# A change to a kernel

A Trainium2 kernel in Tile. Each change is traced through the code before it is run; then its result is given, and at the end why.

## The reference

~~~python
import numpy as np
import jax
import jax.numpy as jnp
def _softmax(x, axis=-1):
    return jax.nn.softmax(x, axis=axis)
def _gelu(x):
    return jax.nn.gelu(x, approximate=True)
def _silu(x):
    return jax.nn.silu(x)
def _sigmoid(x):
    return jax.nn.sigmoid(x)
def _layernorm(x, axis=-1, eps=1e-05):
    m = jnp.mean(x, axis=axis, keepdims=True)
    v = jnp.var(x, axis=axis, keepdims=True)
    return (x - m) / jnp.sqrt(v + eps)
def _scatter_add(tgt, idx, src, axis=0):
    return tgt.at[idx].add(src)
def _segment_sum(src, seg, n):
    return jax.ops.segment_sum(src, seg, n)
kernel_name = 'mk_adaln_d1_jaxref_r4_66d669'
def setup_inputs(seed: int=0):
    np.random.seed(seed)
    _w = jnp.asarray
    def _L0_attn_setup():
        import jax, jax.numpy as jnp
        import numpy as np
        H = 16
        E = 256
        D = E // H
        M = 256
        EPS = 1e-12
        key = jax.random.key(seed)
        ks = jax.random.split(key, 12)
        s = 0.02
        B, S = (8, 256)
        return {'hidden_states': jax.random.normal(ks[0], (B, S, E), jnp.float32), 'Wq': jax.random.normal(ks[1], (E, E), jnp.float32) * s, 'bq': jnp.zeros((E,), jnp.float32), 'Wk': jax.random.normal(ks[2], (E, E), jnp.float32) * s, 'bk': jnp.zeros((E,), jnp.float32), 'Wv': jax.random.normal(ks[3], (E, E), jnp.float32) * s, 'bv': jnp.zeros((E,), jnp.float32), 'dist_emb': jax.random.normal(ks[4], (2 * M - 1, D), jnp.float32) * s, 'Wo': jax.random.normal(ks[5], (E, E), jnp.float32) * s, 'bo': jnp.zeros((E,), jnp.float32), 'ln_gamma': jnp.ones((E,), jnp.float32), 'ln_beta': jnp.zeros((E,), jnp.float32)}
    _L0_attn_in = _L0_attn_setup()
    def _L0_ffn_setup():
        import jax, jax.numpy as jnp
        import numpy as np
        B, T, D_IN, D_OUT = (4, 512, 256, 256)
        N_EXPERTS, N_ACTIVE = (8, 2)
        key = jax.random.key(seed)
        k1, k2, k3, k4, k5 = jax.random.split(key, 5)
        s_in = 1.0 / np.sqrt(D_IN)
        x = jax.random.normal(k1, (B, T, D_IN), dtype=jnp.float32)
        w_router = jax.random.uniform(k2, (N_EXPERTS, D_IN), jnp.float32, -s_in, s_in)
        b_router = jax.random.uniform(k3, (N_EXPERTS,), jnp.float32, -s_in, s_in)
        w_experts = jax.random.uniform(k4, (N_EXPERTS, D_OUT, D_IN), jnp.float32, -s_in, s_in)
        b_experts = jax.random.uniform(k5, (N_EXPERTS, D_OUT), jnp.float32, -s_in, s_in)
        return {'x': x, 'w_router': w_router, 'b_router': b_router, 'w_experts': w_experts, 'b_experts': b_experts}
    _L0_ffn_in = _L0_ffn_setup()
    _L0_c = _w((lambda *s: np.random.randn(*s).astype(np.float32) * 0.05)(16, 256))
    _L0_wmod = _w((lambda *s: np.random.randn(*s).astype(np.float32) * 0.05)(256, 6 * 256) * 256 ** (-0.5))
    _d = {'L0_attn_hidden_states': _L0_attn_in['hidden_states'], 'L0_attn_Wq': _L0_attn_in['Wq'], 'L0_attn_bq': _L0_attn_in['bq'], 'L0_attn_Wk': _L0_attn_in['Wk'], 'L0_attn_bk': _L0_attn_in['bk'], 'L0_attn_Wv': _L0_attn_in['Wv'], 'L0_attn_bv': _L0_attn_in['bv'], 'L0_attn_dist_emb': _L0_attn_in['dist_emb'], 'L0_attn_Wo': _L0_attn_in['Wo'], 'L0_attn_bo': _L0_attn_in['bo'], 'L0_attn_ln_gamma': _L0_attn_in['ln_gamma'], 'L0_attn_ln_beta': _L0_attn_in['ln_beta'], 'L0_ffn_w_router': _L0_ffn_in['w_router'], 'L0_ffn_b_router': _L0_ffn_in['b_router'], 'L0_ffn_w_experts': _L0_ffn_in['w_experts'], 'L0_ffn_b_experts': _L0_ffn_in['b_experts'], 'L0_c': _L0_c, 'L0_wmod': _L0_wmod}
    _x0 = _d['L0_attn_hidden_states']
    _d['L0_attn_hidden_states'] = jax.random.normal(jax.random.fold_in(jax.random.key(seed), 1), (16, 512, 256), dtype=_x0.dtype)
    del _x0
    return _d
def reference(L0_attn_hidden_states, L0_attn_Wq, L0_attn_bq, L0_attn_Wk, L0_attn_bk, L0_attn_Wv, L0_attn_bv, L0_attn_dist_emb, L0_attn_Wo, L0_attn_bo, L0_attn_ln_gamma, L0_attn_ln_beta, L0_ffn_w_router, L0_ffn_b_router, L0_ffn_w_experts, L0_ffn_b_experts, L0_c, L0_wmod):
    def _L0_attn_ref(hidden_states, Wq, bq, Wk, bk, Wv, bv, dist_emb, Wo, bo, ln_gamma, ln_beta):
        import jax, jax.numpy as jnp
        import numpy as np
        H = 16
        E = 256
        D = E // H
        M = 256
        EPS = 1e-12
        B, S, _ = hidden_states.shape
        def heads(x):
            return x.reshape(B, S, H, D).transpose(0, 2, 1, 3)
        q = heads(hidden_states @ Wq + bq)
        k = heads(hidden_states @ Wk + bk)
        v = heads(hidden_states @ Wv + bv)
        scores = jnp.einsum('bhqd,bhkd->bhqk', q, k)
        pos_l = jnp.arange(S)[:, None]
        pos_r = jnp.arange(S)[None, :]
        dist_idx = pos_l - pos_r + M - 1
        pos_emb = dist_emb[dist_idx]
        rel_q = jnp.einsum('bhld,lrd->bhlr', q, pos_emb)
        rel_k = jnp.einsum('bhrd,lrd->bhlr', k, pos_emb)
        scores = (scores + rel_q + rel_k) / jnp.sqrt(jnp.asarray(D, scores.dtype))
        probs = jax.nn.softmax(scores, axis=-1)
        ctx = jnp.einsum('bhqk,bhkd->bhqd', probs, v)
        ctx = ctx.transpose(0, 2, 1, 3).reshape(B, S, E)
        h = ctx @ Wo + bo + hidden_states
        mu = jnp.mean(h, axis=-1, keepdims=True)
        var = jnp.mean(jnp.square(h - mu), axis=-1, keepdims=True)
        out = (h - mu) * jax.lax.rsqrt(var + EPS) * ln_gamma + ln_beta
        return out
    def _L0_ffn_ref(x, w_router, b_router, w_experts, b_experts):
        import jax, jax.numpy as jnp
        import numpy as np
        B, T, D_IN, D_OUT = (4, 512, 256, 256)
        N_EXPERTS, N_ACTIVE = (8, 2)
        gamma = jax.nn.softmax(jnp.einsum('btd,ed->bte', x, w_router) + b_router, axis=-1)
        _, expert_ids = jax.lax.top_k(gamma, N_ACTIVE)
        mask = (expert_ids[..., None] == jnp.arange(N_EXPERTS)).any(axis=-2)
        y_all = jnp.einsum('btd,eod->bteo', x, w_experts) + b_experts
        y = jnp.einsum('bte,bteo->bto', mask.astype(x.dtype), y_all)
        return y
    x = L0_attn_hidden_states
    mod = (_silu(L0_c) @ L0_wmod).reshape(L0_c.shape[0], 6, 1, -1)
    sa, ca, ga, sb, cb, gb = (mod[:, 0], mod[:, 1], mod[:, 2], mod[:, 3], mod[:, 4], mod[:, 5])
    ga = (2 * (ga >= 0) - 1) * jnp.maximum(jnp.abs(ga), 0.25)
    gb = (2 * (gb >= 0) - 1) * jnp.maximum(jnp.abs(gb), 0.25)
    h = _layernorm(x, axis=-1) * (1 + ca) + sa
    x = x + ga * _L0_attn_ref(h, L0_attn_Wq, L0_attn_bq, L0_attn_Wk, L0_attn_bk, L0_attn_Wv, L0_attn_bv, L0_attn_dist_emb, L0_attn_Wo, L0_attn_bo, L0_attn_ln_gamma, L0_attn_ln_beta)
    h = _layernorm(x, axis=-1) * (1 + cb) + sb
    x = x + gb * _L0_ffn_ref(h, L0_ffn_w_router, L0_ffn_b_router, L0_ffn_w_experts, L0_ffn_b_experts)
    return x
_drawn_inputs = setup_inputs
def setup_inputs(seed=0):
    import zlib
    import numpy as np
    out = dict(_drawn_inputs(seed))
    spreads = {'L0_attn_bq': (0.0, 0.8),
     'L0_attn_bk': (0.0, 2.0),
     'L0_attn_bv': (0.0, 0.38),
     'L0_attn_bo': (0.0, 0.308),
     'L0_attn_ln_gamma': (1.0, 0.2),
     'L0_attn_ln_beta': (0.0, 0.1)}
    factors = {'L0_attn_Wq': 8.0,
     'L0_attn_Wk': 8.0,
     'L0_attn_Wv': 7.136,
     'L0_attn_dist_emb': 8.0,
     'L0_attn_Wo': 3.45,
     'L0_ffn_b_experts': 4.674}
    for name, (base, spread) in spreads.items():
        noise = np.random.default_rng([zlib.crc32(name.encode()), seed]).standard_normal(out[name].shape)
        drawn = base * np.exp(spread * noise) if base else spread * noise
        out[name] = jnp.asarray(drawn.astype(out[name].dtype))
    for name, factor in factors.items():
        out[name] = (out[name] * factor).astype(out[name].dtype)
    return out
~~~

## The kernel

This version passes the check below. Parts that the changes do not touch are left out, as marked.

~~~python
from contextlib import ExitStack
import concourse.bass as bass
import concourse.tile as tile
from concourse import mybir
from concourse.masks import make_identity
from concourse._compat import with_exitstack
F32 = mybir.dt.float32
U32 = mybir.dt.uint32
AF = mybir.ActivationFunctionType
ALU = mybir.AluOpType
AX = mybir.AxisListType
PSUM = bass.MemoryType.PSUM
DRAM = bass.MemoryType.DRAM
P = 128
E = 256
S = 512
H = 16
D = 16
NX = 8
EPS_ADA = 1e-5
EPS_ATT = 1e-12
NP = 64
HB = 8
LQ = 64
RK = 128
VW = 17
@with_exitstack
def adaln_attention_moe_kernel(
    ctx: ExitStack,
    tc: tile.TileContext,
    x: bass.AP,
    wq: bass.AP,
    bq: bass.AP,
    wk: bass.AP,
    bk: bass.AP,
    wv: bass.AP,
    bv: bass.AP,
    dist_t: bass.AP,
    dist_rt: bass.AP,
    wo: bass.AP,
    bo: bass.AP,
    gamma: bass.AP,
    beta: bass.AP,
    wr_t: bass.AP,
    br: bass.AP,
    we_t: bass.AP,
    be: bass.AP,
    c: bass.AP,
    wmod: bass.AP,
    out: bass.AP,
):
    nc = tc.nc
    NB = x.shape[0]
    NL = S // P
    NE = E // P
    PE_ENGINES = {
        mybir.EngineType.PE, mybir.EngineType.DVE, mybir.EngineType.Activation,
        mybir.EngineType.Pool, mybir.EngineType.SP,
    }
    const = ctx.enter_context(tc.tile_pool(name="const", bufs=1))
    dram = ctx.enter_context(tc.tile_pool(name="dram", bufs=1, space=DRAM))
    ident = const.tile([P, P], F32, name="ident")
    make_identity(nc, ident)
    par = const.tile([P, 2], F32, name="par")
    mhalf = const.tile([P, NL], F32, name="mhalf")
    nc.gpsimd.memset(mhalf, -0.5)
    modT = const.tile([P, 4, NE, NB], F32, name="modT")
    t_f = const.tile([P, 2, 2 * S], F32, name="t_f")
    t_r = const.tile([P, 2, 2 * S], F32, name="t_r")
# ... lines 70 to 76 stand in the diff
    h_d = [dram.tile([P, NE, S], F32, tag=f"h_{b}", name=f"h_d{b}") for b in range(NB)]
    v_d = [dram.tile([P, NL, H * VW + 16], F32, tag=f"v_{b}", name=f"v_d{b}") for b in range(NB)]
    e_d = {
        (kind, s): dram.tile([8, 2, P, 4, P], F32, tag=f"e{kind}{s}", name=f"e{kind}_d{s}")
        for kind in "qk"
        for s in range(2)
    }
    rel_d = [dram.tile([P, P, S], F32, tag=f"rel_{n}", name=f"rel_d{n}") for n in range(8)]
    with tc.tile_pool(name="setup", bufs=1) as su, tc.tile_pool(
        name="setup_ps", bufs=2, space=PSUM
    ) as sups:
        for cc in range(NE):
            for pa in range(2):
                for t in range(4):
                    row = cc * P + t * 32 + pa * D
                    nc.sync.dma_start(
                        out=wo_sb[pa * 64 + t * D : pa * 64 + (t + 1) * D, cc, :],
                        in_=wo[row : row + D, :],
                    )
        m8 = su.tile([P, 8], F32, name="m8")
        nc.gpsimd.memset(m8, 1.0)
        nc.gpsimd.affine_select(
            out=m8, in_=m8, compare_op=ALU.is_ge, fill=0.0,
            base=0, pattern=[[-16, 8]], channel_multiplier=1,
        )
        nc.gpsimd.affine_select(
            out=m8, in_=m8, compare_op=ALU.is_ge, fill=0.0,
            base=15, pattern=[[16, 8]], channel_multiplier=-1,
        )
        nc.vector.tensor_reduce(
            par, m8.rearrange("p (t a) -> p a t", a=2), AX.X, ALU.add
        )
        c_sb = su.tile([NB, E], F32, name="c_sb")
        nc.sync.dma_start(out=c_sb, in_=c)
        wm = su.tile([P, NE, 6 * E], F32, name="wm")
        nc.scalar.dma_start(out=wm, in_=wmod.rearrange("(kc p) n -> p kc n", p=P))
        gb_in = su.tile([NB, 2, E], F32, name="gb_in")
        nc.sync.dma_start(out=gb_in[:, 0, :], in_=gamma.partition_broadcast(NB))
        nc.sync.dma_start(out=gb_in[:, 1, :], in_=beta.partition_broadcast(NB))
        ext = su.tile([D, 2 * S], F32, name="ext")
        nc.sync.dma_start(out=ext[:, 0:256], in_=dist_t[:, 255:511])
        nc.sync.dma_start(out=ext[:, 256:767], in_=dist_t)
        nc.vector.tensor_copy(ext[:, 767:1024], ext[:, 766:767].to_broadcast([D, 257]))
        rev = su.tile([D, 2 * S], F32, name="rev")
        nc.scalar.dma_start(out=rev[:, 256:767], in_=dist_rt)
        nc.scalar.dma_start(out=rev[:, 767:1023], in_=dist_rt[:, 0:256])
        nc.vector.tensor_copy(rev[:, 0:256], rev[:, 256:257].to_broadcast([D, 256]))
        nc.gpsimd.memset(t_f, 0.0)
        nc.vector.memset(t_r, 0.0)
        for t in range(4):
            for i in range(2):
                rows = slice(32 * t + 16 * i, 32 * t + 16 * i + 16)
                nc.sync.dma_start(out=t_f[rows, i, i : 2 * S], in_=ext[:, 0 : 2 * S - i])
                nc.scalar.dma_start(
                    out=t_r[rows, i, i : 2 * S - 1], in_=rev[:, 0 : 2 * S - 1 - i]
                )
        sc = su.tile([NB, E], F32, name="sc")
        nc.scalar.activation(sc, c_sb, AF.Exp, scale=-1.0)
        nc.vector.tensor_scalar(sc, sc, 1.0, None, ALU.add)
        nc.vector.reciprocal(sc, sc)
        nc.vector.tensor_tensor(sc, sc, c_sb, ALU.mult)
        scT = su.tile([P, NE, NB], F32, name="scT")
        for cc in range(NE):
            pt = sups.tile([P, NB], F32, tag="sps", name=f"scT_{cc}")
            nc.tensor.transpose(pt, sc[:, cc * P : (cc + 1) * P], ident[:NB, :NB])
            nc.vector.tensor_copy(scT[:, cc, :], pt)
        pm = sups.tile([P, 4, NE, NB], F32, tag="sps", name="pm")
        for k, kind in enumerate((0, 1, 3, 4)):
            for cc in range(NE):
                col = kind * E + cc * P
# ... lines 147 to 152 left out
        for k in (1, 3):
            nc.vector.tensor_scalar(modT[:, k], modT[:, k], 1.0, None, ALU.add)
        pg = sups.tile([NB, 2, E], F32, tag="sps", name="pg")
        for k, kind in enumerate((2, 5)):
            for kc in range(NE):
                nc.tensor.matmul(
                    pg[:, k, :], scT[:, kc, :], wm[:, kc, kind * E : (kind + 1) * E],
                    start=(kc == 0), stop=(kc == NE - 1),
                )
        gates = su.tile([NB, 2, E], F32, name="gates")
        nc.vector.tensor_copy(gates, pg)
        sign = su.tile([NB, 2, E], F32, name="sign")
        nc.vector.tensor_scalar(sign, gates, 0.0, 2.0, ALU.is_ge, ALU.mult)
        nc.vector.tensor_scalar(sign, sign, -1.0, None, ALU.add)
        mag = su.tile([NB, 2, E], F32, name="mag")
        nc.vector.scalar_tensor_tensor(mag, gates, -1.0, gates, ALU.mult, ALU.max)
        nc.vector.tensor_scalar(mag, mag, 0.25, None, ALU.max)
        nc.vector.tensor_tensor(gates, mag, sign, ALU.mult)
        gm = su.tile([NB, 3, E], F32, name="gm")
        nc.vector.tensor_tensor(gm[:, 0, :], gates[:, 0, :], gb_in[:, 0, :], ALU.mult)
        nc.vector.tensor_tensor(gm[:, 1, :], gates[:, 0, :], gb_in[:, 1, :], ALU.mult)
        nc.vector.tensor_copy(gm[:, 2, :], gates[:, 1, :])
        nc.sync.dma_start(out=gates_d, in_=gm)
    ctx.enter_context(tc.manual_schedule(engines=PE_ENGINES))
    ps = ctx.enter_context(tc.tile_pool(name="ps", bufs=7, space=PSUM))
    ps_c = ctx.enter_context(tc.tile_pool(name="ps_c", bufs=1, space=PSUM))
    rblk = ctx.enter_context(tc.tile_pool(name="rblk", bufs=2))
    stp = ctx.enter_context(tc.tile_pool(name="stp", bufs=5))
    def bank(name):
        return ps.tile([P, S], F32, tag="g", name=name)
    class Rel:
        def __init__(self):
            self.qe = {}
            self.ke = {}
            self.r = {}
        @staticmethod
        def at(n):
            s, m = n // 32, n % 32
            return s, m // 8, m % 8 // 2, m % 2
        def wants(self, n):
            s, lb, rb, lh = self.at(n)
            w = []
            if rb == 0:
                w += [("q", s, lb * 2 + lh, g) for g in range(2)]
            if lh == 0:
                w += [("k", s, rb * 2 + g // 2, g % 2) for g in range(4)]
            return w
        def load(self, w):
            kind, s, o, g = w
            e = stp.tile([P, 4, P], F32, tag=f"{kind}e", name=f"{kind}e_{s}_{o}_{g}")
            nc.sync.dma_start(out=e, in_=e_d[kind, s][o, g])
            (self.qe if kind == "q" else self.ke)[(o, g)] = e
        def q_set(self, n, g):
            s, lb, rb, lh = self.at(n)
            if g == 0:
                self.r[n] = rblk.tile([P, LQ, RK], F32, tag="r", name=f"r_{n}")
            e = self.qe[(lb * 2 + lh, g // 2)]
# ... lines 210 to 216 stand in the diff
                        e[32 * t : 32 * t + 32, (g % 2) * 2 + a, :],
# ... lines 218 to 228 stand in the diff
            bs = [bank(f"pk_{n}_{g}_{t}") for t in range(4)]
            for a in range(4):
                for t in range(4):
                    rp = rb * RK + 32 * g + 8 * t + 2 * a
                    m0 = S - 1 + lb * P + lh * LQ - rp
                    nc.tensor.matmul(
                        bs[t][:, a * 128 : (a + 1) * 128],
                        e[32 * t : 32 * t + 32, a, :],
                        t_f[32 * t : 32 * t + 32, :, m0 : m0 + LQ],
                        start=True, stop=True,
                    )
            for t in range(4):
                o = 32 * g + 8 * t
                dst = self.r[n][:, :, o : o + 8]
                nc.vector.tensor_tensor(
                    dst, bs[t].rearrange("p (r l) -> p l r", r=8), dst, ALU.add
                )
        def store(self, n):
            s, lb, rb, lh = self.at(n)
            nc.scalar.dma_start(
                out=rel_d[s * 4 + lb][
                    :, lh * LQ : (lh + 1) * LQ, rb * RK : (rb + 1) * RK
                ],
                in_=self.r.pop(n),
            )
# ... lines 254 to 261 stand in the diff
            nc.sync.dma_start(out=w_sb[name], in_=w.rearrange("(kc p) n -> p kc n", p=P))
        bcol = pcon.tile([P, 3, NE], F32, name="bcol")
        for n, bias in enumerate((bq, bk, bo)):
# ... lines 265 to 272 stand in the diff
            mv = p2.tile([P, NL, 2], F32, tag="mv", name=f"mv_{b}")
            for lb in range(NL):
                nc.vector.bn_stats(stats[:, lb, :], xt[:, lb, :])
                nc.vector.bn_aggr(mv[:, lb, :], stats[:, lb, :])
            rstd = p2.tile([P, NL], F32, tag="rstd", name=f"rstd_{b}")
            sqrt_inv(rstd, mv[:, :, 1], EPS_ADA)
            for lb in range(NL):
                nc.vector.tensor_scalar(
# ... lines 281 to 287 stand in the diff
                for lb in range(NL):
                    nc.tensor.transpose(
                        pt[:, lb * P : (lb + 1) * P], xt[:, lb, cc * P : (cc + 1) * P], ident
                    )
                nc.scalar.activation(
# ... lines 293 to 305 stand in the diff
                for cc in range(NE):
                    pp = bank(f"{name}p_{b}_{cc}")
                    for kc in range(NE):
                        nc.tensor.matmul(
                            pp, w_sb[name][:, kc, cc * P : (cc + 1) * P], hT[:, kc, :],
                            start=(kc == 0), stop=(kc == NE - 1),
                        )
                    nc.scalar.activation(
                        te[:, cc, :], pp, AF.Identity, bias=bcol[:, n, cc : cc + 1]
                    )
                    nc.sync.dma_start(
                        out=dst[bb * H + cc * 8 : bb * H + cc * 8 + 8].rearrange(
                            "h d l -> (h d) l"
# ... lines 319 to 325 stand in the diff
                pp = bank(f"vp_{b}_{rb}")
                for kc in range(NE):
                    nc.tensor.matmul(
                        pp[:, 0:E], hT[:, kc, rb * P : (rb + 1) * P], w_sb["wv"][:, kc, :],
                        start=(kc == 0), stop=(kc == NE - 1),
                    )
                nc.vector.tensor_tensor(
                    v[:, rb, 0 : H * VW].rearrange("p (h d) -> p h d", d=VW)[:, :, 0:D],
                    pp[:, 0:E].rearrange("p (h d) -> p h d", d=D),
# ... lines 335 to 357 stand in the diff
                        nc.tensor.transpose(
                            pt[:, j * P : (j + 1) * P],
# ... lines 360 to 374 stand in the diff
            for g in range(4):
                rel.k_set(n, g)
# ... lines 377 to 406 stand in the diff
    u3 = ctx.enter_context(tc.tile_pool(name="u3", bufs=3))
    we_sb = fcon.tile([P, NE, NX * E], F32, name="we_sb")
    nc.sync.dma_start(out=we_sb, in_=we_t.rearrange("(kc p) n -> p kc n", p=P))
    wr_sb = fcon.tile([P, NE, NX], F32, name="wr_sb")
    nc.sync.dma_start(out=wr_sb, in_=wr_t.rearrange("(kc p) n -> p kc n", p=P))
    be_sb = fcon.tile([NX, E], F32, name="be_sb")
    nc.sync.dma_start(out=be_sb, in_=be)
    br_b = fcon.tile([P, NX], F32, name="br_b")
    nc.sync.dma_start(out=br_b, in_=br.partition_broadcast(P))
    iota8 = fcon.tile([P, NX], F32, name="iota8")
    nc.gpsimd.iota(
        iota8, pattern=[[1, NX]], base=0, channel_multiplier=0,
        allow_small_or_imprecise_dtypes=True,
    )
    def place(u):
        s, lb, bb = u // 32, u % 32 // 8, u % 8
        return s, lb, bb, s * HB + bb
    units = {}
    def load_scores(u, g):
        s, lb, bb, b = place(u)
        h0 = bb * H + (g // 2) * 8 + g % 2
        st = sp.tile([P, 4, S], F32, tag="s", name=f"s_{u}_{g}")
        nc.sync.dma_start(
            out=st, in_=rel_d[s * 4 + lb][h0 : h0 + 7 : 2].rearrange("h l r -> l h r")
        )
        units[u]["s", g] = st
    def load_k(u, cc):
        s, lb, bb, b = place(u)
        kt = kp.tile([P, S], F32, tag="k", name=f"k_{u}_{cc}")
        nc.sync.dma_start(
            out=kt,
            in_=k_d[s][bb * H + cc * 8 : bb * H + cc * 8 + 8].rearrange("h d l -> (h d) l"),
        )
        units[u]["k", cc] = kt
    def load_q(u):
        s, lb, bb, b = place(u)
        lcols = slice(lb * P, (lb + 1) * P)
        qs = u1.tile([P, NE, P], F32, tag="qs", name=f"qs_{u}")
        for cc in range(NE):
            nc.sync.dma_start(
                out=qs[:, cc, :],
                in_=q_d[s][bb * H + cc * 8 : bb * H + cc * 8 + 8, :, lcols].rearrange(
# ... lines 449 to 454 stand in the diff
        units[u]["q"] = qm
    def load_rest(u):
        s, lb, bb, b = place(u)
        lcols = slice(lb * P, (lb + 1) * P)
        v = u2.tile([P, NL, H * VW + 16], F32, tag="v", name=f"vu_{u}")
        nc.sync.dma_start(out=v, in_=v_d[b])
        units[u]["v"] = v
    def load_tail(u):
        s, lb, bb, b = place(u)
        lcols = slice(lb * P, (lb + 1) * P)
        hb = u1.tile([P, NE, P], F32, tag="hb", name=f"hbu_{u}")
        nc.sync.dma_start(out=hb, in_=h_d[b][:, :, lcols])
        xt = u1.tile([P, E], F32, tag="x", name=f"xu_{u}")
        nc.sync.dma_start(out=xt, in_=x[b, lcols, :])
        gt = u1.tile([P, 2, E], F32, tag="gt", name=f"gt_{u}")
        nc.sync.dma_start(out=gt, in_=gates_d[b, 0:2].partition_broadcast(P))
        gf = u2.tile([P, E], F32, tag="gf", name=f"gf_{u}")
        nc.sync.dma_start(out=gf, in_=gates_d[b, 2].partition_broadcast(P))
        units[u].update(h=hb, x=xt, g=gt, gf=gf)
    def content(u, g):
        t_ = units[u]
        cc, pa = g // 2, g % 2
        bs = [bank(f"qk_{u}_{g}_{t}") for t in range(4)]
        for t in range(4):
            rows = slice(32 * t, 32 * t + 32)
            nc.tensor.matmul(
                bs[t], t_["q"][rows, pa, cc, :], t_["k", cc][rows, :], start=True, stop=True
            )
        mx = u3.tile([P, 4], F32, tag="mx", name=f"mx_{u}_{g}")
        st = t_["s", g]
        for t in range(4):
            nc.vector.tensor_tensor_reduce(
                st[:, t, :], bs[t], st[:, t, :], 0.25, -3.0e38, ALU.add, ALU.max,
                mx[:, t : t + 1],
            )
        nc.vector.tensor_scalar(mx, mx, -1.0, None, ALU.mult)
        t_["m", g] = mx
    def exps(u, g, ts):
        t_ = units[u]
        for t in ts:
            nc.scalar.activation(
                t_["s", g][:, t, :], t_["s", g][:, t, :], AF.Exp, bias=t_["m", g][:, t : t + 1]
            )
    def turn(u, g, t, on_act):
        t_ = units[u]
        pt = bank(f"pt_{u}_{g}_{t}")
        for rb in range(NL):
            cols = slice(rb * P, (rb + 1) * P)
            nc.tensor.transpose(pt[:, cols], t_["s", g][:, t, cols], ident)
        pT = tp.tile([P, S], F32, tag="pT", name=f"pT_{u}_{g}_{t}")
        if on_act:
            nc.scalar.copy(pT, pt)
        else:
            nc.vector.tensor_copy(pT, pt)
        t_["p", g, t] = pT
    def context(u, g):
        t_ = units[u]
# ... lines 512 to 514 left out
        pTs = [t_.pop(("p", g, t)) for t in range(4)]
        for rb in range(NL):
            for t in range(4):
                h = (g // 2) * 8 + 2 * t + g % 2
                nc.tensor.matmul(
                    pc[32 * t : 32 * t + 32, g, :],
                    t_["v"][:, rb, h * VW : h * VW + 32],
                    pTs[t][:, rb * P : (rb + 1) * P],
                    start=(rb == 0), stop=(rb == NL - 1), tile_position=(0, 32 * t),
                )
        if g == 3:
            cT = u1.tile([P, 4, P], F32, tag="cT", name=f"cT_{u}")
            nc.scalar.copy(cT, pc)
            t_["cT"] = cT
    def back(u):
        t_ = units[u]
# ... lines 531 to 533 left out
                pcl[:, 4 * g : 4 * g + 4, :].rearrange("p h d -> p (h d)"), t_["cT"][:, g, :],
                ident,
            )
        rsum = u2.tile([P, H], F32, tag="rsum", name=f"rsum_{u}")
        nc.vector.reciprocal(rsum, pcl[:, :, D])
        cx = u1.tile([P, H, D], F32, tag="cx", name=f"cx_{u}")
        nc.vector.tensor_tensor(
            cx, pcl[:, :, 0:D], rsum.unsqueeze(2).to_broadcast([P, H, D]), ALU.mult
        )
        t_["cx"] = cx.rearrange("p h d -> p (h d)")
    def contextT(u):
        t_ = units[u]
        pct = bank(f"pct_{u}")
        for cc in range(NE):
            cols = slice(cc * P, (cc + 1) * P)
            nc.tensor.transpose(pct[:, cols], t_["cx"][:, cols], ident)
        cxT = u1.tile([P, NE, P], F32, tag="cxT", name=f"cxT_{u}")
        nc.scalar.copy(cxT.rearrange("p c l -> p (c l)"), pct[:, 0:E])
        t_["cxT"] = cxT
    def project(u):
        t_ = units[u]
        ph = bank(f"ph_{u}")[:, 0:E]
        for cc in range(NE):
            cols = slice(cc * P, (cc + 1) * P)
            nc.tensor.matmul(
                ph[:, cols], t_["h"][:, cc, :], ident, start=True, stop=False,
                is_transpose=True,
            )
            for kc in range(NE):
                nc.tensor.matmul(
                    ph[:, cols], t_["cxT"][:, kc, :], wo_sb[:, kc, cols],
                    start=False, stop=(kc == NE - 1),
                )
        stats = u2.tile([P, 6], F32, tag="stats", name=f"stats2_{u}")
        mv = u2.tile([P, 2], F32, tag="mv", name=f"mv2_{u}")
        nc.vector.bn_stats(stats, ph)
        nc.vector.bn_aggr(mv, stats)
        rstd = u2.tile([P, 1], F32, tag="rstd", name=f"rstd2_{u}")
        sqrt_inv(rstd, mv[:, 1:2], EPS_ATT)
        t_["ln"] = (ph, mv, rstd)
    def residual(u):
        t_ = units[u]
        ph, mv, rstd = t_.pop("ln")
        x2 = u2.tile([P, E], F32, tag="x2", name=f"x2_{u}")
        nc.vector.tensor_scalar(x2, ph, mv[:, 0:1], rstd, ALU.subtract, ALU.mult)
        nc.gpsimd.tensor_tensor(x2, x2, t_["g"][:, 0, :], ALU.mult)
        nc.gpsimd.tensor_tensor(x2, x2, t_["g"][:, 1, :], ALU.add)
        nc.gpsimd.tensor_tensor(x2, x2, t_["x"], ALU.add)
        t_["x2"] = x2
    def norm2(u):
        t_ = units[u]
        stats = u2.tile([P, 6], F32, tag="stats", name=f"stats3_{u}")
        mv = u2.tile([P, 2], F32, tag="mv", name=f"mv3_{u}")
        nc.vector.bn_stats(stats, t_["x2"])
        nc.vector.bn_aggr(mv, stats)
# ... lines 589 to 595 stand in the diff
        b = place(u)[3]
        pt = bank(f"fpt_{u}")
        hT = u2.tile([P, NE, P], F32, tag="hT", name=f"fhT_{u}")
        for cc in range(NE):
            cols = slice(cc * P, (cc + 1) * P)
            nc.tensor.transpose(pt[:, cols], t_["xn"][:, cols], ident)
        for cc in range(NE):
            nc.scalar.activation(
                hT[:, cc, :], pt[:, cc * P : (cc + 1) * P], AF.Identity,
                bias=modT[:, 2, cc, b : b + 1], scale=modT[:, 3, cc, b : b + 1],
            )
        t_["hT"] = hT
    def route(u):
        t_ = units[u]
        pl = bank(f"fpl_{u}")[:, 0:NX]
        for kc in range(NE):
            nc.tensor.matmul(
                pl, t_["hT"][:, kc, :], wr_sb[:, kc, :], start=(kc == 0), stop=(kc == NE - 1)
            )
        lg = u2.tile([P, NX], F32, tag="lg", name=f"flg_{u}")
        nc.vector.tensor_tensor(lg, pl, br_b, ALU.add)
        top = u2.tile([P, 8], F32, tag="top", name=f"ftop_{u}")
        nc.vector.max(out=top, in_=lg)
        idx = u2.tile([P, 8], U32, tag="idx", name=f"fidx_{u}")
        nc.vector.max_index(out=idx, in_max=top, in_values=lg)
        idf = u2.tile([P, 2], F32, tag="idf", name=f"fidf_{u}")
        nc.vector.tensor_copy(idf, idx[:, 0:2])
        first = u2.tile([P, NX], F32, tag="first", name=f"ffirst_{u}")
        nc.vector.tensor_scalar(first, iota8, idf[:, 0:1], None, ALU.is_equal)
        mask = u2.tile([P, NX], F32, tag="mask", name=f"fmask_{u}")
        nc.vector.scalar_tensor_tensor(
            mask, iota8, idf[:, 1:2], first, ALU.is_equal, ALU.add
        )
        t_["mask"] = mask
    def mask_t(u):
        t_ = units[u]
        pmt = bank(f"fpmt_{u}")[0:NX, 0:P]
        nc.tensor.transpose(pmt, t_["mask"], ident)
        maskT = u1.tile([NX, P], F32, tag="maskT", name=f"fmaskT_{u}")
        nc.scalar.copy(maskT, pmt)
        t_["maskT"] = maskT
    def bias(u):
        t_ = units[u]
        pb = bank(f"fpb_{u}")[:, 0:E]
        nc.tensor.matmul(pb, t_["maskT"], be_sb, start=True, stop=True)
        y = u2.tile([P, E], F32, tag="y", name=f"fy_{u}")
        nc.scalar.copy(y, pb)
        t_["y"] = y
    def experts(u, pr):
        t_ = units[u]
        py = bank(f"fpy_{u}_{pr}")
        for kc in range(NE):
            nc.tensor.matmul(
                py, t_["hT"][:, kc, :], we_sb[:, kc, pr * 2 * E : (pr + 1) * 2 * E],
                start=(kc == 0), stop=(kc == NE - 1),
            )
        for j in range(2):
            e = 2 * pr + j
            nc.vector.scalar_tensor_tensor(
                t_["y"], py[:, j * E : (j + 1) * E], t_["mask"][:, e : e + 1], t_["y"],
# ... lines 656 to 666 stand in the diff
    for u in range(NP):
        z = 16 * u
# ... lines 669 to 710 stand in the diff
    import numpy as np
    import concourse.bacc as bacc
    from concourse.bass_utils import run_bass_kernel_spmd
    a = {k: np.asarray(v) for k, v in inputs.items()}
    dist_t = a["L0_attn_dist_emb"].T
    experts_t = a["L0_ffn_w_experts"].transpose(2, 0, 1)
    layout = [
        ("x", a["L0_attn_hidden_states"]),
        ("wq", a["L0_attn_Wq"]),
        ("bq", a["L0_attn_bq"]),
        ("wk", a["L0_attn_Wk"]),
        ("bk", a["L0_attn_bk"]),
        ("wv", a["L0_attn_Wv"]),
        ("bv", a["L0_attn_bv"]),
        ("dist_t", dist_t),
        ("dist_rt", dist_t[:, ::-1]),
        ("wo", a["L0_attn_Wo"]),
        ("bo", a["L0_attn_bo"]),
        ("gamma", a["L0_attn_ln_gamma"]),
        ("beta", a["L0_attn_ln_beta"]),
        ("wr_t", a["L0_ffn_w_router"].T),
        ("br", a["L0_ffn_b_router"]),
        ("we_t", experts_t.reshape(experts_t.shape[0], -1)),
        ("be", a["L0_ffn_b_experts"]),
        ("c", a["L0_c"]),
        ("wmod", a["L0_wmod"]),
    ]
    nc = bacc.Bacc("TRN2", target_bir_lowering=False, num_devices=1)
    arrays, args = {}, []
    for name, v in layout:
        v = np.ascontiguousarray(v)
        arrays[f"in_{name}"] = v
        args.append(
            nc.dram_tensor(
                f"in_{name}", v.shape, mybir.dt.from_np(v.dtype), kind="ExternalInput"
            ).ap()
        )
    shape = a["L0_attn_hidden_states"].shape
    args.append(nc.dram_tensor("out_x", shape, F32, kind="ExternalOutput").ap())
    with tile.TileContext(nc) as tc:
        adaln_attention_moe_kernel(tc, *args)
    r = run_bass_kernel_spmd(nc, [arrays], core_ids=[0])
    return r.results[0]["out_x"]
~~~

## The check

Each version is built for the chip and then run in the instruction-level simulator with its race detector on. The run must end, and the outputs must be finite and agree with the reference within bounds. A version can fail by a data race, a semaphore race, a deadlock, NaN or inf, wrong values, a read of memory that it has not written, or a refusal by the build. The simulator fills memory that was never written with NaN and refuses most reads of bytes that still belong to an earlier tile. Tile gives a tile its slot at its first write; tiles of one tag take their slots in the order in which the code first writes them, while other ready work may be reordered; a deadlock over slots is found when the kernel is built. The race detector takes semaphore waits and drains, with what follows from them, as order. Queue order serves between TensorE's matmuls and transposes, except in the row-tile case below; on another engine it does not order a compute instruction's write after an earlier compute instruction's read, whatever the distance. It also counts as data races, when nothing orders them, two engines on one PSUM bank and 32-partition quadrant, reads included; two matmuls from different row tiles of one tiling mode into one bank and quadrant; and two Pool instructions in which different Q7 cores both read or both write the same 16 partitions, the cores being counted from each operand's start partition. A wait on an engine's compute instruction covers its earlier compute instructions. Most reads of SBUF or PSUM bytes last written under another tensor's name are refused, padding included.

## Change 1, to the kernel above

~~~diff
--- before.py
+++ after.py
@@ -70,7 +70,7 @@
     wo_sb = const.tile([P, NE, E], F32, name="wo_sb")
     gates_d = dram.tile([NB, 3, E], F32, name="gates_d")
     def sqrt_inv(dst, var, eps):
-        nc.gpsimd.tensor_scalar(dst, var, eps, None, ALU.add)
+        nc.vector.tensor_scalar(dst, var, eps, None, ALU.add)
         nc.gpsimd.tensor_tensor(dst, dst, mhalf[:, : dst.shape[1]], ALU.pow)
     q_d = [dram.tile([P, D, S], F32, tag=f"q_{s}", name=f"q_d{s}") for s in range(2)]
     k_d = [dram.tile([P, D, S], F32, tag=f"k_{s}", name=f"k_d{s}") for s in range(2)]
@@ -210,7 +210,7 @@
             bs = [bank(f"pq_{n}_{g}_{t}") for t in range(4)]
             for a in range(2):
                 for t in range(4):
-                    lp = lb * P + lh * LQ + 16 * g + 4 * t + 2 * a
+                    lp = lb * P + lh * LQ + 16 * g + 8 * a + 2 * t
                     m0 = S - 1 - lp + rb * RK
                     nc.tensor.matmul(
                         bs[t][:, a * 256 : (a + 1) * 256],
@@ -218,11 +218,11 @@
                         t_r[32 * t : 32 * t + 32, :, m0 : m0 + RK],
                         start=True, stop=True,
                     )
+            dst = self.r[n][:, 16 * g : 16 * g + 16, :].rearrange(
+                "p (a t i) r -> p t a (i r)", a=2, t=4
+            )
             for t in range(4):
-                o = 16 * g + 4 * t
-                nc.scalar.copy(
-                    self.r[n][:, o : o + 4, :].rearrange("p l r -> p (l r)"), bs[t]
-                )
+                nc.scalar.copy(dst[:, t], bs[t].rearrange("p (a c) -> p a c", a=2))
         def k_set(self, n, g):
             s, lb, rb, lh = self.at(n)
             e = self.ke[(rb * 2 + g // 2, g % 2)]
@@ -254,8 +254,8 @@
     rel = Rel()
     with ExitStack() as pro:
         pcon = pro.enter_context(tc.tile_pool(name="pcon", bufs=1))
-        p1 = pro.enter_context(tc.tile_pool(name="p1", bufs=1))
         p2 = pro.enter_context(tc.tile_pool(name="p2", bufs=2))
+        p3 = pro.enter_context(tc.tile_pool(name="p3", bufs=3))
         w_sb = {}
         for name, w in (("wq", wq), ("wk", wk), ("wv", wv)):
             w_sb[name] = pcon.tile([P, NE, E], F32, tag=name, name=f"{name}_sb")
@@ -265,8 +265,8 @@
             nc.sync.dma_start(out=bcol[:, n, :], in_=bias.rearrange("(cc p) -> p cc", p=P))
         bv_b = pcon.tile([P, E], F32, name="bv_b")
         nc.sync.dma_start(out=bv_b, in_=bv.partition_broadcast(P))
-        def prepare(b):
-            s, bb = b // HB, b % HB
+        xts = {}
+        def normalize(b):
             xt = p2.tile([P, NL, E], F32, tag="xt", name=f"xt_{b}")
             nc.sync.dma_start(out=xt, in_=x[b].rearrange("(lb p) e -> p lb e", p=P))
             stats = p2.tile([P, NL, 6], F32, tag="stats", name=f"stats_{b}")
@@ -281,7 +281,10 @@
                     xt[:, lb, :], xt[:, lb, :], mv[:, lb, 0:1], rstd[:, lb : lb + 1],
                     ALU.subtract, ALU.mult,
                 )
-            yield
+            xts[b] = xt
+        def prepare(b):
+            s, bb = b // HB, b % HB
+            xt = xts.pop(b)
             hT = p2.tile([P, NE, S], F32, tag="hT", name=f"hT_{b}")
             for cc in range(NE):
                 pt = bank(f"hTp_{b}_{cc}")
@@ -293,13 +296,15 @@
                     hT[:, cc, :], pt, AF.Identity,
                     bias=modT[:, 0, cc, b : b + 1], scale=modT[:, 1, cc, b : b + 1],
                 )
+            if b + 1 < NB:
+                normalize(b + 1)
+            yield
             hb = p2.tile([P, NE, S], F32, tag="hb", name=f"hb_{b}")
             for cc in range(NE):
                 nc.gpsimd.tensor_scalar(
                     hb[:, cc, :], hT[:, cc, :], bcol[:, 2, cc : cc + 1], None, ALU.add
                 )
             nc.sync.dma_start(out=h_d[b], in_=hb)
-            yield
             for n, name in enumerate(("wq", "wk")):
                 te = p2.tile([P, NE, S], F32, tag=f"{name}e", name=f"{name}e_{b}")
                 dst = (q_d, k_d)[n][s]
@@ -319,7 +324,7 @@
                         ),
                         in_=te[:, cc, :],
                     )
-                yield
+                    yield
             v = p2.tile([P, NL, H * VW + 16], F32, tag="v", name=f"v_{b}")
             nc.gpsimd.memset(v, 1.0)
             for rb in range(NL):
@@ -335,23 +340,39 @@
                     bv_b.rearrange("p (h d) -> p h d", d=D),
                     ALU.add,
                 )
+                if rb % 2 == 1:
+                    yield
             nc.sync.dma_start(out=v_d[b], in_=v)
+        def stationary(s):
+            jobs = [("q", 0), ("q", 1)] + [("k", o) for o in range(8)]
+            jobs += [("q", o) for o in range(2, 8)]
+            raws = []
+            def load():
+                if jobs:
+                    kind, o = jobs.pop(0)
+                    raw = p3.tile([P, D, 64], F32, tag="raw", name=f"raw_{kind}{s}_{o}")
+                    src = (q_d if kind == "q" else k_d)[s]
+                    nc.sync.dma_start(out=raw, in_=src[:, :, o * 64 : (o + 1) * 64])
+                    raws.append((kind, o, raw))
+            load()
+            load()
             yield
-        def stationary(s, kind):
-            src = (q_d if kind == "q" else k_d)[s]
-            for o in range(8):
-                raw = p2.tile([P, D, 64], F32, tag="raw", name=f"raw_{kind}{s}_{o}")
-                nc.sync.dma_start(out=raw, in_=src[:, :, o * 64 : (o + 1) * 64])
+            while raws:
+                kind, o, raw = raws.pop(0)
+                load()
                 rot = p2.tile([P, 8, 8, D], F32, tag="rot", name=f"rot_{kind}{s}_{o}")
                 if kind == "q":
-                    v = raw.rearrange("p d (g t a i) -> p g a t i d", g=4, t=4, a=2)
+                    nc.vector.tensor_copy(
+                        rot.rearrange("p j m d -> p (j m) d"),
+                        raw.rearrange("p d l -> p l d"),
+                    )
                 else:
                     v = raw.rearrange("p d (g t a i) -> p g a t i d", g=2, t=4, a=4)
-                for j in range(8):
-                    n = v.shape[2]
-                    nc.gpsimd.tensor_copy(
-                        rot[:, j].rearrange("p (t i) d -> p t i d", i=2), v[:, j // n, j % n]
-                    )
+                    for j in range(8):
+                        nc.vector.tensor_copy(
+                            rot[:, j].rearrange("p (t i) d -> p t i d", i=2),
+                            v[:, j // 4, j % 4],
+                        )
                 for g in range(2):
                     pt = bank(f"ep_{kind}{s}_{o}_{g}")
                     for j in range(4):
@@ -360,15 +381,12 @@
                             rot[:, 4 * g + j].rearrange("p m d -> p (m d)"), ident,
                         )
                     e = p2.tile([P, 4, P], F32, tag="e", name=f"e_{kind}{s}_{o}_{g}")
-                    if g == 0:
-                        nc.scalar.copy(e.rearrange("p j b -> p (j b)"), pt)
-                    else:
-                        nc.vector.tensor_copy(e.rearrange("p j b -> p (j b)"), pt)
+                    nc.scalar.copy(e.rearrange("p j b -> p (j b)"), pt)
                     nc.sync.dma_start(out=e_d[kind, s][o, g], in_=e)
+                yield
         def blocks(n):
             for w in rel.wants(n):
                 rel.load(w)
-            yield
             for g in range(4):
                 rel.q_set(n, g)
                 yield
@@ -377,30 +395,29 @@
                 yield
             rel.store(n)
         LEAD = 9
+        def chain(gens):
+            for g in gens:
+                yield from g
+        def merge(a, na, b, nb):
+            done = 0
+            for i, _ in enumerate(a):
+                while done * na < (i + 1) * nb and next(b, b) is not b:
+                    done += 1
+            for _ in b:
+                pass
+        normalize(0)
         for b in range(HB):
             for _ in prepare(b):
                 pass
-        for kind in "qk":
-            stationary(0, kind)
-        gens = [blocks(n) for n in range(LEAD)]
-        for b in range(HB, NB):
-            work = prepare(b)
-            other = gens.pop(0)
-            for _ in work:
-                next(other, None)
-                next(other, None)
-            for _ in other:
-                pass
-        for other in gens:
-            for _ in other:
-                pass
-        for kind in "qk":
-            stationary(1, kind)
+        merge(
+            chain([prepare(b) for b in range(HB, NB)] + [stationary(1)]), 7 * HB + 17,
+            chain([stationary(0)] + [blocks(n) for n in range(LEAD)]), 17 + 8 * LEAD,
+        )
         for w in rel.wants(LEAD):
             rel.load(w)
     fcon = ctx.enter_context(tc.tile_pool(name="fcon", bufs=1))
     sp = ctx.enter_context(tc.tile_pool(name="sp", bufs=4))
-    tp = ctx.enter_context(tc.tile_pool(name="tp", bufs=5))
+    tp = ctx.enter_context(tc.tile_pool(name="tp", bufs=6))
     kp = ctx.enter_context(tc.tile_pool(name="kp", bufs=3))
     u1 = ctx.enter_context(tc.tile_pool(name="u1", bufs=1))
     u2 = ctx.enter_context(tc.tile_pool(name="u2", bufs=2))
@@ -449,6 +466,9 @@
                     "h d l -> (h d) l"
                 ),
             )
+        units[u]["qs"] = qs
+    def mask_q(u):
+        qs = units[u].pop("qs")
         qm = u2.tile([P, 2, NE, P], F32, tag="qm", name=f"qm_{u}")
         for pa in range(2):
             nc.gpsimd.tensor_scalar(qm[:, pa], qs, par[:, pa : pa + 1], None, ALU.mult)
@@ -589,7 +609,7 @@
         rstd = u2.tile([P, 1], F32, tag="rstd", name=f"rstd3_{u}")
         sqrt_inv(rstd, mv[:, 1:2], EPS_ADA)
         xn = u1.tile([P, E], F32, tag="xn", name=f"xn_{u}")
-        nc.gpsimd.tensor_scalar(xn, t_["x2"], mv[:, 0:1], rstd, ALU.subtract, ALU.mult)
+        nc.vector.tensor_scalar(xn, t_["x2"], mv[:, 0:1], rstd, ALU.subtract, ALU.mult)
         t_["xn"] = xn
     def modulate(u):
         t_ = units[u]
@@ -656,11 +676,12 @@
                 ALU.mult, ALU.add,
             )
         if pr == NX // 2 - 1:
-            s, lb, bb, b = place(u)
             nc.gpsimd.tensor_tensor(t_["y"], t_["y"], t_["gf"], ALU.mult)
             nc.gpsimd.tensor_tensor(t_["y"], t_["y"], t_["x2"], ALU.add)
-            nc.sync.dma_start(out=out[b, lb * P : (lb + 1) * P, :], in_=t_["y"])
-            del units[u]
+    def finish(u):
+        s, lb, bb, b = place(u)
+        nc.sync.dma_start(out=out[b, lb * P : (lb + 1) * P, :], in_=units[u]["y"])
+        del units[u]
     slots = {}
     def at(slot, order, fn, *args):
         slots.setdefault(slot, []).append((order, len(slots.get(slot, ())), fn, args))
@@ -669,42 +690,45 @@
         for g in range(4):
             q0 = z + 4 * g
             at(q0 - 12, 0, load_scores, u, g)
-            at(q0 - 4, 1, content, u, g)
-            at(q0 - 2, 5, exps, u, g, (0, 1))
-            at(q0 - 1, 5, exps, u, g, (2, 3))
+            at(q0 - 4, 5, content, u, g)
+            at(q0 - 2, 7, exps, u, g, (0, 1))
+            at(q0 - 1, 7, exps, u, g, (2, 3))
             for t in range(4):
-                at(q0 + t, 3, turn, u, g, t, q0 + t - z >= 8)
-            at(q0 + 5, 2, context, u, g)
-        at(z - 15, 0, lambda u: units.setdefault(u, {}), u)
+                at(q0 + t, 3, turn, u, g, t, t > 0)
+            at(q0 + 5, 4, context, u, g)
+        at(z - 16, 0, lambda u: units.setdefault(u, {}), u)
         at(z - 13, 0, load_k, u, 0)
         at(z - 6, 0, load_k, u, 1)
-        at(z - 12, 0, load_q, u)
-        at(z - 8, 0, load_rest, u)
-        at(z + 12, 0, load_tail, u)
+        at(z - 15, 0, load_q, u)
+        at(z - 7, 0, mask_q, u)
+        at(z - 9, 0, load_rest, u)
+        at(z + 15, 0, load_tail, u)
         z += 16
-        at(z + 2, 6, back, u)
-        at(z + 4, 6, contextT, u)
-        at(z + 6, 6, project, u)
-        at(z + 7, 6, residual, u)
-        at(z + 9, 6, norm2, u)
-        at(z + 10, 6, modulate, u)
-        at(z + 12, 6, route, u)
-        at(z + 14, 6, mask_t, u)
-        at(z + 16, 0, bias, u)
+        at(z + 3, 6, back, u)
+        at(z + 5, 3.5, contextT, u)
+        at(z + 7, 6, project, u)
+        at(z + 8, 0, residual, u)
+        at(z + 10, 0, norm2, u)
+        at(z + 11, 6, modulate, u)
+        at(z + 13, 7, route, u)
+        at(z + 15, 7, mask_t, u)
+        at(z + 16, 7, bias, u)
         for pr in range(4):
-            at(z + 16 + 2 * pr, 7, experts, u, pr)
+            at(z + 18 + 4 * pr, 6, experts, u, pr)
+        at(z + 33, 0, finish, u)
         z -= 16
         n = u + LEAD
         if n < NP:
-            for g in range(4):
-                at(z + 1 + 2 * g, 4, rel.q_set, n, g)
-                at(z + 9 + 2 * g, 4, rel.k_set, n, g)
-            at(z + 17, 0, rel.store, n)
+            for g, o in enumerate((1, 5, 9, 11)):
+                at(z + o, 6 if o % 4 == 1 else 2, rel.q_set, n, g)
+            for g, o in enumerate((13, 15, 19, 23)):
+                at(z + o, 6 if o % 4 == 1 else 2, rel.k_set, n, g)
+            at(z + 25, 0, rel.store, n)
         if n + 1 < NP:
-            for j, w in enumerate(rel.wants(n + 1)):
-                at(z + 10 + j, 0, rel.load, w)
-    first = min(slots)
-    for n in range(first, max(slots) + 1):
+            for w in rel.wants(n + 1):
+                o = 8 + w[3] if w[0] == "q" else (12, 14, 16, 20)[w[2] % 2 * 2 + w[3]]
+                at(z + o, 0, rel.load, w)
+    for n in range(min(slots), max(slots) + 1):
         for _, _, fn, args in sorted(slots.get(n, ()), key=lambda e: e[:2]):
             fn(*args)
 def kernel(**inputs):
~~~

### Trace

1. The diff, hunk by hunk.
- `sqrt_inv`: the add moves from Pool to DVE; `dst` is `rstd`.
- `q_set`: `lp` becomes `16*g + 8*a + 2*t`, and the copy goes to a strided view of `r_n`.
- Prologue pools: `p1` goes; `p3` (3 bufs) takes tag `raw`.
- `normalize` is split from `prepare`; `xts` carries `xt`; yields move.
- `stationary` becomes a generator with preloaded `raw`; its rotation copies go to DVE and its `e` copies to ACT.
- `chain` and `merge` replace the prologue loops.
- `tp` goes from 5 to 6 bufs.
- `mask_q` is split from `load_q`; `xn` moves to DVE; `finish` is split from `experts`.
- The slot table is renumbered, among others for content, exps, load_q, load_rest, load_tail, context, tail stages, `rel.q_set`, `rel.k_set`, `rel.store`, `rel.load`.

2. `sqrt_inv` and `xn`. Both operate on SBUF operands with legal scalars. `pow` stays on Pool and reads `dst` after DVE wrote it; that is a tile dependency, which Tile synchronises. Closed.

3. Does the new `q_set` order match `rot`? For kind `q`, `rot` now holds `l` in plain order, with j holding rows 8j to 8j+7. `e[..., (g % 2) * 2 + a, :]` of file `g // 2` is j = 2g + a, so l = 16g + 8a + m, with m = 2t + i for the 32 partitions at 32t. The matmul uses `lp = ... + 16g + 8a + 2t`, with i supplied by `t_r`'s second index. The destination `"p (a t i) r -> p t a (i r)"` with a=2, t=4 puts (a, t, i) at 8a + 2t + i. Source `bs[t]` viewed as (a, 256) has the same shape, and i and r are contiguous. Values agree.

4. `raw` slots. Two loads precede the loop. Each trip pops one and loads one, so three are live: the popped one (read later in the trip), one queued and one new. `p3` has 3. The next trip's load follows the popped tile's copies. Closed by `bufs=3`. `xt` has one live and one new in `p2` with 2; `normalize(b + 1)` comes after the transposes of b.

5. `merge`. b yields 17 + 72 = 89 times, a yields 56 + 17 = 73. `stationary(0)` comes before `blocks(0)` in one chain, so `e_d` for s=0 is written before `rel.load`. `stationary(1)` follows prepare(8..15), and by a's 57th trip b is far past its 17th, so the two never share `raw`. No yield falls between taking a bank and its evacuation. The last `for _ in b` exhausts b. After that blocks 0 to 8 are stored.

6. Space. Base: const up to 19712, `rblk` 65536, `stp` 20480, in all 105728. Main adds: fcon up to 17792, sp 32768, tp 12288, kp 6144, u1 10752, u2 large tags 21504, u2 small tags up to 2560, mx 384. Total 209920 against about 208 KiB (the usable size the Trainium skill's SBUF page gives). It fits. The prologue is smaller.

7. `pT` slots. Group g makes four at q0 to q0+3; the next group makes two at q0+4 and q0+5 (order 3), and `context` at q0+5 has order 4. Six live, `bufs=6`. Closed exactly.

8. Score tiles. Load at q0-12, last turn at q0+3. The fourth load after it comes at q0+4; `sp` has 4. Closed.

9. Unit tiles, with Z = 16u.
- `qs`: Z-15 to Z-7, next load Z+1.
- `hb`, `x`, `gt`: Z+15 to at latest Z+24, next Z+31.
- `gf`: Z+15 to Z+46 (`experts` pr=3), and with two bufs the slot is needed at Z+47.
- `cT` Z+17 to Z+19; `cx` Z+19 to Z+21; `xn` Z+26 to Z+27; `maskT` Z+31 to Z+32.
- `y` Z+32 to Z+49, slot needed at Z+64.
- `finish` at Z+49 is the last use of `units[u]`.
- `ph` is held from Z+23 order 6 to Z+24 order 0.

All close. The allocation of `pc` and `pcl` is on left-out lines; `back` at Z+19 is before the next unit's first `context` at Z+21.

10. `rel_d` in DRAM: does every store come before the scores that read it? The writer is `at(z + 25, 0, rel.store, n)` with n = u + 9; before the change it was z + 17. The reader is `at(q0 - 12, 0, load_scores, u, g)`, which takes `rel_d[s * 4 + lb][h0 : h0 + 7 : 2]`, all 128 l and all 512 r.
`Rel.at(n)` makes eight blocks per (s, lb): n = 8k to 8k+7. Unit u = 8k is the first to read `rel_d[k]`.
First trip k=0: blocks 0 to 7 come from the prologue. Fine.
k=1: block 15 has u' = 6, so its store is in slot 96 + 25 = 121. Unit 8 has z = 128, so `load_scores(8, 0)` is in slot 116 and `load_scores(8, 1)` in slot 120. The load is emitted before the store.

11. Is slot 121 really later? The `z += 16` is undone by `z -= 16` before `n = u + LEAD`, so z = 96 for u = 6. `LEAD = 9` is unchanged. Slots run in ascending order, `for n in range(min(slots), ...)`. Block 15's `k_set` calls also sit at 96 + 13, 15, 19, 23 = 109, 111, 115, 119, so at 116 even the last addition is undone. In the old table the store was at 96 + 17 = 113, before 116. The change breaks this.

12. What is read? Block 15: s=0, lb=1, rb=3, lh=1, i.e. `rel_d[1][:, 64:128, 384:512]`. Each `rel_d` is its own DRAM tile with its own tag, and this region has no other writer, so at slot 116 it has never been written. Tile derives dependencies from the traced order, so the later store waits for the load (a write after a read), not the reverse. No race and no cycle arises; the load simply precedes the store. Middle trip k=4 (u=32): load at 500, store of block 39 from u' = 30 at 505. Last k=7: load at 884, store of 63 from u' = 54 at 889. Same lead of five slots each time.

13. Block 14 (u' = 5): store at 105, before 116. Only the eighth block of each group is late, for g = 0 and 1 of unit 8k.

14. `r` tiles: block n spans Z+1 to Z+25, and n+2 starts at Z+33; `rblk` has 2. Closed.

15. Ranking. The one fault is steps 10 to 12: `load_scores(8, 0)` reads never-written DRAM on every schedule. The bytes would be NaN fill, and the scores would carry NaN through `tensor_tensor_reduce`, so a report as NaN (E) is possible. The cause and first event is the unwritten read, so the forecast is G.

Verdict before the run: it reads memory that it has not written, or goes out of bounds (chance of passing: 4 in 100).

### Result

The version produced NaN or inf.

~~~text
NonfiniteError: rel_d1_114 has 32768 nan elements, 12.5%
~~~

## Trying a fix

Steps 10 to 12 found it: `rel_d1` is `rel_d[1]`, and the 32768 NaNs are 4 heads by 64 by 128 of the 4 by 128 by 512 read, 12.5%, block 15's missing part. `LEAD` cures every group and keeps the new slot table.

~~~diff
--- before.py
+++ after.py
@@ -395,5 +395,5 @@
                 yield
             rel.store(n)
-        LEAD = 9
+        LEAD = 10
         def chain(gens):
             for g in gens:
~~~

Block 8k+7 is now stored from unit 8k-3, in slot 128k-23, before the first read in slot 128k-12; block 15 moves from 121 to 105. Block 9 joins the prologue, and `rel.wants(10)` preloads four `ke` files into five slots. Block 10 keeps the four `qe` files of blocks 8 and 9. File distances and space stay as they were. The remaining risk is a later fault that the NaN hid. Chance of passing: 88 in 100.

The patched version passed the check.

The patched version passed, though it was not run on a chip. The run confirms the cure: each group's last block is now stored before the first load of its `rel_d` tile, so that load gets its wait. The slot table stays as the change set it. Block 9's work moves out of the unit schedule into the prologue. The run does not test the change's other hunks one by one.

## Why change 1 failed

Tile orders a read only after the writes traced before it. A load traced ahead of a store gets no wait for it, and the later store waits for the load instead. The rule rests on Tile's access history over the traced order.

The old `at(z + 17, 0, rel.store, n)` protected these lines: block 15 was stored in slot 113, three slots before the load.

A chip would be harmed too: the load would fetch whatever bytes DRAM held there, giving wrong scores.

The trace in hindsight. The real cause was reached before the run, in steps 10 to 12, and the passing patched version bears it out: only the lead changed.

Step 15 ranked the unwritten read above NaN. The check reported NaN, and on the DRAM operand of the load itself, before `tensor_tensor_reduce` could carry it on.

The pass also leaves no failure from step 9's open point, the allocation of `pc` and `pcl`, though those lines are left out and the run does not show why they hold.

To carry over. When a software-pipelined schedule moves a store to a later slot or a load to an earlier one, recompute, for the last producer of each group, its store slot against the first consumer's load slot, including the lead constant.
